# A change to a kernel

A Trainium2 kernel in raw Bass. Each change is traced through the code before it is run; then its result is given, and at the end why.

## The inputs

From the reference program:

~~~python
kernel_name = 'mk_seq_postln_d1_jaxref_r4_2d740a'
_drawn_inputs = setup_inputs
def setup_inputs(seed: int=0):
    np.random.seed(seed)
    _w = jnp.asarray
    def _L0_attn_setup():
        import jax, jax.numpy as jnp
        import numpy as np
        B, T, C = (2, 512, 512)
        NH, NKV, HD = (16, 8, 64)
        SOFTCAP = 50.0
        ROPE_BASE = 10000.0
        def _rotate_half(x):
            x1, x2 = (x[..., :x.shape[-1] // 2], x[..., x.shape[-1] // 2:])
            return jnp.concatenate((-x2, x1), axis=-1)
        def _rope_cos_sin(t, head_dim, dtype):
            inv_freq = 1.0 / ROPE_BASE ** (jnp.arange(0, head_dim, 2, dtype=jnp.int32).astype(jnp.float32) / head_dim)
            pos = jnp.arange(t, dtype=jnp.float32)
            freqs = pos[:, None] * inv_freq[None, :]
            emb = jnp.concatenate((freqs, freqs), axis=-1)
            return (jnp.cos(emb).astype(dtype)[None, None], jnp.sin(emb).astype(dtype)[None, None])
        key = jax.random.key(seed)
        ks = jax.random.split(key, 5)
        s = 0.02
        return {'X': jax.random.normal(ks[0], (B, T, C), dtype=jnp.float32), 'Wq': jax.random.normal(ks[1], (C, NH * HD), dtype=jnp.float32) * s, 'Wk': jax.random.normal(ks[2], (C, NKV * HD), dtype=jnp.float32) * s, 'Wv': jax.random.normal(ks[3], (C, NKV * HD), dtype=jnp.float32) * s, 'Wo': jax.random.normal(ks[4], (NH * HD, C), dtype=jnp.float32) * s}
    _L0_attn_in = _L0_attn_setup()
    def _L0_ffn_setup():
        import jax, jax.numpy as jnp
        import numpy as np
        EPS = 1e-07
        def per_token_quant_int8(x, eps=EPS):
            absmax = jnp.max(jnp.abs(x), axis=-1, keepdims=True)
            scale = jnp.maximum(absmax, eps) / 127.0
            q = jnp.clip(jnp.round(x / scale), -128, 127).astype(jnp.int8)
            return (q, scale)
        key = jax.random.key(seed)
        k1, k2, k3, k4 = jax.random.split(key, 4)
        B, S, IN, OUT = (4, 1024, 512, 512)
        x = jax.random.normal(k1, (B, S, IN), dtype=jnp.float32)
        weight = jax.random.randint(k2, (OUT, IN), -127, 128, dtype=jnp.int32).astype(jnp.int8)
        w_scale = jax.random.uniform(k3, (OUT, 1), dtype=jnp.float32) * 0.01 + 0.0001
        bias = jax.random.normal(k4, (OUT,), dtype=jnp.float32)
        return {'x': x, 'weight': weight, 'w_scale': w_scale, 'bias': bias}
    _L0_ffn_in = _L0_ffn_setup()
    _d = {'L0_attn_X': _L0_attn_in['X'], 'L0_attn_Wq': _L0_attn_in['Wq'], 'L0_attn_Wk': _L0_attn_in['Wk'], 'L0_attn_Wv': _L0_attn_in['Wv'], 'L0_attn_Wo': _L0_attn_in['Wo'], 'L0_ffn_weight': _L0_ffn_in['weight'], 'L0_ffn_w_scale': _L0_ffn_in['w_scale'], 'L0_ffn_bias': _L0_ffn_in['bias']}
    _x0 = _d['L0_attn_X']
    _d['L0_attn_X'] = jax.random.normal(jax.random.fold_in(jax.random.key(seed), 1), (4, 1024, 512), dtype=_x0.dtype)
    del _x0
    return _d
def setup_inputs(seed=0):
    import zlib
    import numpy as np
    out = dict(_drawn_inputs(seed))
    spreads = {}
    factors = {'L0_attn_Wq': 8.0, 'L0_attn_Wk': 8.0}
    for name, (base, spread) in spreads.items():
        noise = np.random.default_rng([zlib.crc32(name.encode()), seed]).standard_normal(out[name].shape)
        drawn = base * np.exp(spread * noise) if base else spread * noise
        out[name] = jnp.asarray(drawn.astype(out[name].dtype))
    for name, factor in factors.items():
        out[name] = (out[name] * factor).astype(out[name].dtype)
    return out
~~~

## The kernel

This version passes the check below. Parts that the changes do not touch are left out, as marked.

~~~python
from contextlib import ExitStack
import numpy as np
import concourse.bass as bass
from concourse import mybir
ALU = mybir.AluOpType
ACT = mybir.ActivationFunctionType
F32 = mybir.dt.float32
F32R = mybir.dt.float32r
BF16 = mybir.dt.bfloat16
F16 = mybir.dt.float16
I8 = mybir.dt.int8
I32 = mybir.dt.int32
AX_X = mybir.AxisListType.X
P = 128
NH, NKV, HD = 16, 8, 64
SOFTCAP = 50.0
SCORE_SCALE = 256.0 ** -0.5
ROPE_BASE = 10000.0
QUANT_EPS, LN_EPS = 1e-7, 1e-5
ROUND = 12582912.0
def attention_block(
    nc: bass.Bass,
# ... lines 23 to 34 left out
):
    B, T, C = X.shape
    NT = T // P
    KC = C // P
    REP = NH // NKV
    KO = NH * HD // P
    G = 4
    GQ = T // G
    HT = T // 2
    UB = 4
    U = UB * B
    XU = 4
    XW = T // XU
    ONE = HD
    VJ = HD + 1
    V_LO = NKV * VJ
    VW = V_LO + NKV * HD
    assert (T, C, REP, HD, KC, NT) == (1024, 512, 2, 64, 4, 8)
    def whole(c):
        return [[(c, kt)] for kt in range(2 * c + 1)]
    SCORE_BANKS = whole(0) + [[(0, 1), (1, 3)]] + whole(1) + whole(2) + [[(2, 5), (3, 7)]] + whole(3)
    NS = len(SCORE_BANKS) // 2
    NB = NKV * NS
    def strips(s):
        found = []
        for i in range(2):
            for n, (c, kt) in enumerate(SCORE_BANKS[2 * s + i]):
                late = kt == 2 * c + 1
                found.append((c, kt, i * 512 + n * GQ, c * GQ + late * P, P if late else GQ))
        return found
    def diagonals(s):
        found = []
        for i in range(2):
            for n, (c, kt) in enumerate(SCORE_BANKS[2 * s + i]):
                if kt == 2 * c:
                    found.append((i * 512, 2, GQ))
                elif kt == 2 * c + 1 and n == 0:
                    found.append((i * 512, 4, P))
        return found
    LAST_TILE = [max(s for s in range(NS) if any(f[0] == c for f in strips(s))) for c in range(G)]
    MASKS = [len(diagonals(s)) for s in range(NS)]
    LAG = 3
    PRING = LAG + 1
    HRING = LAG
    XRING = 2
    FRING = 3
    YRING = 3
    UW = 3 * 2 * KC * P
    w_scratch = nc.dram_tensor("w_scratch", [P, UB * UW], F32, kind="Internal").ap()
    wv_scratch = nc.dram_tensor("wv_scratch", [P, 2 * KC * C], F32, kind="Internal").ap()
    wo_scratch = nc.dram_tensor("wo_scratch", [P, 2 * KO * C], F32, kind="Internal").ap()
    y_scratch = nc.dram_tensor("y_scratch", [G, VJ, KO, REP * GQ], F32, kind="Internal").ap()
    r_scratch = nc.dram_tensor("r_scratch", [2, G, KO * REP * GQ], F32, kind="Internal").ap()
# ... lines 88 to 90 left out
    with ExitStack() as ctx:
        place = {}
        def sb(name, shape, dt=F32):
            place[name] = (nc.sbuf_base + 31) // 32 * 32
            return ctx.enter_context(nc.sbuf_tensor(name, shape, dt))
        def over(name, base, shape, dt, skip=0):
            return nc.alloc_sbuf_tensor_at(name, shape, dt, offset=place[base] + skip)
        def sem(name):
            return ctx.enter_context(nc.semaphore(name))
        KB = 1024
# ... lines 101 to 113 left out
        bias = over("bias", "w_ring", [P, C], F32, skip=14 * KB)
# ... lines 115 to 120 left out
        q16 = over("q16", "prob_hi", [P, C], BF16, skip=4 * C)
        q16T = over("q16T", "prob_hi", [P, KC, P], BF16, skip=6 * C)
# ... lines 123 to 151 left out
        rstd = sb("rstd", [P, 2])
        shift = sb("shift", [P, 2])
        minus_half = sb("minus_half", [P, 1])
        round_up = sb("round_up", [P, 1])
        round_down = sb("round_down", [P, 1])
# ... lines 157 to 159 left out
        inv_scale = sb("inv_scale", [P, 1])
        blocks = probs[:, :, :].rearrange("p a (h c) -> p (a h) c", h=2)
        FFN_BLOCK = (2, 4, 5)
        q_big = blocks[:, 3, :]
        ps = ctx.enter_context(nc.psum_tensor("ps", [P, 8, 512], F32))
        SPREAD_BANK, PV_BANK, PROJ_BANK = 2, 4, 6
        scores = ps[:, 0:4, :].rearrange("p (a h) c -> p a (h c)", a=2)
        q16_ps = ps[:, PV_BANK, 0:C // 2].bitcast(BF16)
        def ffn_ps(b, t):
            return ps[:, t - NT + 2, :] if b == B - 1 and t >= NT - 2 else ps[:, PV_BANK + 1, :]
# ... lines 170 to 240 left out
        y_hi_done = sem("y_hi_done")
        y_lo_done = sem("y_lo_done")
        o_done = sem("o_done")
        x1_done = sem("x1_done")
        stat1 = sem("stat1")
        mv1 = sem("mv1")
        veps1 = sem("veps1")
        rstd1 = sem("rstd1")
        shift1 = sem("shift1")
        z_done = sem("z_done")
        amax_done = sem("amax_done")
        floor_done = sem("floor_done")
        inv_done = sem("inv_done")
        q_big_done = sem("q_big_done")
        q_done = sem("q_done")
        q_turned = sem("q_turned")
        qT_ready = sem("qT_ready")
        acc_done = sem("acc_done")
        scaled = sem("scaled")
        biased = sem("biased")
        x2_done = sem("x2_done")
        stat2 = sem("stat2")
        mv2 = sem("mv2")
        veps2 = sem("veps2")
        rstd2 = sem("rstd2")
        shift2 = sem("shift2")
        normed = sem("normed")
        wait_passed = sem("wait_passed")
        def rows_upto(b, t):
            return b * NT + t + 1
        def parts_upto(b, u):
            return b * XU + u + 1
        def chunks_upto(m, x):
            return 3 * m + x + 1
        def scores_upto(b, g):
            return b * NB + g + 1
        def groups_upto(b, j, c):
            return (b * NKV + j) * G + c + 1
        def masks_upto(b, g):
            j, s = divmod(g, NS)
            return (b * NKV + j) * sum(MASKS) + sum(MASKS[:s + 1])
        def stores_upto(b, t):
            s = t % FRING
            return 16 * (b * len(range(s, NT, FRING)) + t // FRING + 1)
        def k_puts_upto(m):
            return 32 * (m // 2 + 1)
        def q_puts_upto(m):
            return 64 * (m // 2 + 1)
        def divs_upto(b, c):
            return b * G + c + 1
        def bias_upto(b):
            return 16 * (min(b, B - 2) + 1)
        def unit_scored(m):
            return scores_upto(m // UB, (m % UB + 1) * 2 * NS - 1)
        def place_of(m, x):
            return (3 * m + x) % 2
        def chunk_work(m, x):
            return early[:, :, :] if (m, x) == (0, 2) else work[:, place_of(m, x), :, :]
        def chunk_parts(m, x):
            return early_r[:, :, :] if (m, x) == (0, 2) else work_r[:, place_of(m, x), :, :]
        def wait_put(eng, m, x):
            for i in range(2):
                if x == 0:
                    eng.wait_ge(k_put[m % 2][i], k_puts_upto(m))
                else:
                    eng.wait_ge(q_put[m % 2][x - 1][i], q_puts_upto(m))
        def prob_place(g):
            return (g + 3) % PRING
        def hi_place(g):
            return (g + 2) % HRING
        def y_place(t):
            return (t + 1) % YRING
        def ring_upto(b, t, ring):
            return 16 * (b * len(range(t % ring, NT, ring)) + t // ring + 1)
        def between(m, x):
            return m == 0
        def chunk_bank(m, x):
            return (0, 2, PV_BANK)[x] if between(m, x) else PROJ_BANK
        def v_bank(b, t):
            return (PROJ_BANK + t % 2) if b == 0 or t < 2 or t >= NT - 2 else t % 2
        def rows_at(t):
            return 32 * (t % 2)
        def spread_bank(b, t):
            return PROJ_BANK if (b, t) == (B - 1, 0) else SPREAD_BANK
        def row_tile(t):
            return z[:, t % 2, :] if t % 4 >= 2 else blocks[:, t % 4, :]
        def ffn_tile(t):
            return last_tiles[:, t % 2, :] if t >= NT - 2 else blocks[:, FFN_BLOCK[t % FRING], :]
        def chunk_at(b, u, s, steps):
            m = UB * b + u + 1
            if s in steps and m < U and not between(m, steps.index(s)):
                return m, steps.index(s)
            return None
        def turns(b, u, *steps):
            return tuple(s + (2, 1, 1)[x] for x, s in enumerate(steps)) if u == UB - 1 else \
                tuple(s + 1 for s in steps) if b >= 1 and u == 0 else steps
        def at_end(b, u, s):
            return b >= 1 and u == 0 and s < 2
        def part_at(u, s):
            return {(2, 15): 0, (2, 16): 1, (2, 17): 2, (3, 0): 3}.get((u, s))
        def group_in(b, g):
            if g <= LAG:
                return None
            j, s = divmod(g - LAG - 1, NS)
            return (j, LAST_TILE.index(s)) if s in LAST_TILE else None
        def v_high(t):
            return v[:, t, 0:V_LO].rearrange("p (j e) -> p j e", e=VJ)[:, :, 0:HD]
        def raw_q_half(m, x):
            raw = raw_q1 if m else raw_q0
            return raw[:, :, :].rearrange("p k (h x d) -> p k h x d", x=2, d=HD // 2)[:, :, :, x, :]
        def raw_k_half(m, x):
            raw = raw_k1 if m else raw_k0
            return raw[:, :, :].rearrange("p k (h x d) -> p k h x d", x=2, d=HD // 2)[:, :, :, x, :]
        def k_half(w, x):
            return w_ring[:, 0, w, :, x * HD:(x + 1) * HD].rearrange("p k (h d) -> p k h d", h=2)
        def q_half(w, x):
            return w_ring[:, 1 + x, w, :, :].rearrange("p k (h d) -> p k h d", h=4)
        def put(eng, m, x):
            eng.wait_ge(rope_lo, chunks_upto(m, x))
            if m == 0:
                eng.wait_ge(wk_lo_done, 1)
                eng.wait_ge(wq_lo_done, 1)
            if m == 1:
                eng.wait_ge(wo_stored, 32)
            if m >= 2:
                eng.wait_ge(scored, unit_scored(m - 2))
            if m % UB == 1 and m > 1:
                eng.wait_ge(o_done, rows_upto(m // UB - 1, NT - 1))
            buf = qk[:, m % 2, :, :, :]
            parts = chunk_parts(m, x).bitcast(F32)
            for i in range(2):
                if x == 0:
                    for half in range(2):
                        src = parts[64 * half + 32 * i:64 * half + 32 * (i + 1)].rearrange("p a t -> p (a t)")
                        eng.dma_start(buf[64 * half:64 * (half + 1), i, 2:4, :].rearrange("p a t -> p (a t)").bitcast(F32),
                                      src.unsqueeze(1).broadcast_to([32, 2, 2 * T])).then_inc(k_put[m % 2][i], 16)
                else:
                    cols = slice((x - 1) * HT, x * HT)
                    for r in range(REP):
                        h = REP * i + r
                        for half in range(2):
                            eng.dma_start(buf[64 * half:64 * (half + 1), i, r, cols].bitcast(F32),
                                          parts[32 * h:32 * (h + 1), :, half * HT:(half + 1) * HT]
                                          ).then_inc(q_put[m % 2][x - 1][i], 16)
        def load_wo_lo(eng):
            eng.dma_start(wo[:, 1, :, :].rearrange("p k n -> p (k n)").bitcast(F32),
                          wo_scratch[:, KO * C:2 * KO * C]).then_inc(wo_lo_loaded, 16)
        block = ctx.enter_context(nc.Block())
        @block.sync
        def _(sp):
            def load_x_turned(b, u):
                sp.dma_start(x_raw[:, :, u * XW:(u + 1) * XW], x_cols[b, u]).then_inc(xT_loaded[u], 16)
            def load_x(b, t):
                if t >= XRING:
                    sp.wait_ge(x1_done, rows_upto(b, t - XRING))
                sp.dma_start(x_in[:, t % XRING, :], x_rows[b, t]).then_inc(x_loaded[t % XRING], 16)
            def load_y(b, t):
                if t >= YRING:
                    sp.wait_ge(o_done, rows_upto(b, t - YRING))
                for h in range(REP):
                    n0 = h * GQ + t % 2 * P
                    sp.dma_start(y_raw[h * HD:(h + 1) * HD, y_place(t), :, :], y_scratch[t // 2, 0:HD, :, n0:n0 + P]
                                 ).then_inc(y_loaded[t % YRING], 16)
            def load_div(b, c):
                n = groups_upto(b, NKV - 1, c)
                sp.wait_ge(sums_put[0], 16 * ((n + 1) // 2))
                sp.wait_ge(sums_put[1], 16 * (n // 2))
                sp.dma_start(div[:, c, :], y_scratch[c, ONE].rearrange("j n -> (j n)").rearrange("(p n) -> p n", p=P)
                             ).then_inc(div_loaded[c], 16)
            def store_inverse(b, c):
                sp.wait_ge(inverse_lo, divs_upto(b, c))
                for part in range(2):
                    sp.dma_start(r_scratch[part, c].rearrange("(p n) -> p n", p=P),
                                 inverse[:, part, :].bitcast(F32)).then_inc(div_stored[c], 16)
            def load_rows(b, t):
                sp.wait_ge(div_stored[t // 2], 32 * (b + 1))
                if t < 2:
                    sp.wait_ge(rows_clear, b + 1)
                else:
                    sp.wait_ge(rows_spread, rows_upto(b, t // 2 * 2 - 1))
                for part in range(2):
                    r0 = rows_at(t) + REP * part
                    sp.dma_start(rows[r0:r0 + REP, :].rearrange("h (k n) -> h k n", k=KO).bitcast(F32),
                                 r_scratch[part, t // 2].rearrange("(k h t n) -> t h k n", k=KO, h=REP, t=2)[t % 2]
                                 ).then_inc(rows_loaded[t % 2], 16)
            def ask_wk(m):
                if m >= 1:
                    sp.wait_ge(wk_hi_done, m)
                if m >= 2:
                    sp.wait_ge(wq_lo_done, m)
                sp.dma_start((raw_k1 if m else raw_k0)[:, :, :],
                             Wk.rearrange("(k p) n -> p k n", p=P)[:, :, m * P:(m + 1) * P]).then_inc(wk_raw_in, 16)
            def ask_wq(m):
                if m >= 1:
                    sp.wait_ge(wk_lo_done, m + 1)
                    sp.wait_ge(wq_hi_done, m)
                sp.dma_start((raw_q1 if m else raw_q0)[:, :, :],
                             Wq.rearrange("(k p) n -> p k n", p=P)[:, :, 2 * m * P:2 * (m + 1) * P]
                             ).then_inc(wq_raw_in, 16)
            def keep_wk(m):
                sp.wait_ge(wk_lo_done, m + 1)
                sp.dma_start(w_scratch[:, m * UW:m * UW + UW // 3],
                             w_ring[:, 0, :, :, :].rearrange("p w k n -> p (w k n)").bitcast(F32)).then_inc(wk_kept, 16)
            def keep_wq(m):
                sp.wait_ge(wq_lo_done, m + 1)
                sp.dma_start(w_scratch[:, m * UW + UW // 3:(m + 1) * UW],
                             w_ring[:, 1:3, :, :, :].rearrange("p x w k n -> p (x w k n)").bitcast(F32)
                             ).then_inc(wq_kept, 16)
            def load_wk(m):
                u = m % UB
                if m < 2 * UB:
                    sp.wait_ge(wk_kept, 16 * UB)
                sp.dma_start(w_ring[:, 0, :, :, :].rearrange("p w k n -> p (w k n)").bitcast(F32),
                             w_scratch[:, u * UW:u * UW + UW // 3]).then_inc(wk_loaded, 16)
            def load_wq(m):
                u = m % UB
                if m < 2 * UB:
                    sp.wait_ge(wq_kept, 16 * UB)
                sp.dma_start(w_ring[:, 1:3, :, :, :].rearrange("p x w k n -> p (x w k n)").bitcast(F32),
                             w_scratch[:, u * UW + UW // 3:(u + 1) * UW]).then_inc(wq_loaded, 16)
            def load_wv(b, part):
                if b == 1:
                    sp.wait_ge(wv_stored, 16)
                    sp.wait_ge(wq_lo_done, UB)
                else:
                    sp.wait_ge(x2_done, rows_upto(b - 2, NT - 1))
                cols = slice(part * KC * C // 2, (part + 1) * KC * C // 2)
                sp.dma_start(w_v[:, :, :, :].rearrange("p w k n -> p (w k n)")[:, cols].bitcast(F32),
                             wv_scratch[:, cols]).then_inc(wv_loaded, 16)
            def put_sums(b, j, c):
                n = groups_upto(b, j, c)
                slot = (n - 1) % 2
                sp.wait_ge(sums_kept, n)
                if b >= 1 and (j, c) == (0, 0):
                    for s in range(YRING):
                        sp.wait_ge(y_loaded[s], 2 * ring_upto(b - 1, NT - 1 - (NT - 1 - s) % YRING, YRING))
                    for d in div_loaded:
                        sp.wait_ge(d, 16 * b)
                sp.dma_start(y_scratch[c, :, j, :], sums[0:VJ, slot, :]).then_inc(sums_put[slot], 16)
            load_x_turned(0, 0)
            for n in range(2):
                ks = slice(n * KC // 2, (n + 1) * KC // 2)
                sp.dma_start(raw_v[:, ks, :], Wv.rearrange("(k p) n -> p k n", p=P)[:, ks, :]).then_inc(wv_raw_in[n], 16)
            load_x_turned(0, 1)
            ask_wk(0)
# ... lines 486 to 514 left out
            for b in range(B):
# ... lines 516 to 599 left out
                for t in range(NT):
# ... lines 601 to 609 left out
                    if t == 1 and b + 1 < B:
                        sp.wait_ge(v_summed, rows_upto(b + 1, NT - 1))
                        sp.dma_start(w_scale[:, :], ffn_w_scale.rearrange("n a -> (a n)").partition_broadcast(P)
                                     ).then_inc(w_scale_loaded, 16)
                        sp.dma_start(bias[:, :], ffn_bias.partition_broadcast(P)).then_inc(bias_loaded, 16)
                        load_wk(UB * b + UB + 1)
                        load_wq(UB * b + UB + 1)
        @block.tensor
        def _(pe):
# ... lines 619 to 669 left out
            def turn_tables():
                pe.wait_ge(const_made, 3)
                pe.wait_ge(tables_spread, 1)
                for n, bank in enumerate((PV_BANK, 2)):
                    for t in range(NT):
                        mm = nc.tensor.transpose(ps[:, bank + t // 4, t % 4 * P:(t % 4 + 1) * P],
                                                 tables[:, n, t, :, :].rearrange("p r d -> p (r d)"), ident[:, :])
                    mm.then_inc(tables_turned, 1)
# ... lines 678 to 701 left out
            def weigh(b, g):
# ... lines 703 to 707 left out
                for c, kt, col, q0, w in strips(s):
                    first = (c, kt) == ((c, 0) if c % 2 == 0 else (c, 2 * c + 1))
                    if first and (j, c) == (0, 0) and b >= 1:
                        pe.wait_ge(qT_ready, rows_upto(b - 1, NT - 1))
                    if first and (j, c) == (0, 1) and b >= 1:
                        pe.wait_ge(scaled, rows_upto(b - 1, NT - 1))
# ... lines 714 to 754 left out
                    if t >= 2:
                        pe.wait_ge(x1_done, rows_upto(b, t - 2))
                    elif b + 1 < B:
                        pe.wait_ge(v_lo_done, rows_upto(b + 1, NT - 2 + t))
                    else:
                        pe.wait_ge(proj_read, chunks_upto(U - 1, 2))
                if t == 0 and lo == 2 * KO:
                    pe.wait_ge(wo_lo_loaded, b * 16 + 16)
                for n, (k, a, w) in list(enumerate(products))[lo:hi]:
                    mm = nc.tensor.matmul(bank, (y_lo[:, y_place(t), k, :] if a else y_hi[t % 2][:, k, :]),
                                          wo[:, w, k, :], start=(n == 0), stop=(n == 3 * KO - 1))
                if hi == 3 * KO:
                    mm.then_inc(o_done, 1)
            def turn_q(b, t):
                pe.wait_ge(q_done, rows_upto(b, t))
                if t == 0:
                    pe.wait_ge(sums_kept, groups_upto(b, NKV - 1, G - 1))
                for k in range(KC):
                    mm = nc.tensor.transpose(q16_ps[:, k * P:(k + 1) * P], q16[:, k * P:(k + 1) * P], ident16[:, :])
                mm.then_inc(q_turned, 1)
            def linear(b, t):
                pe.wait_ge(qT_ready, rows_upto(b, t))
                if t == 0:
                    pe.wait_ge(ffn_cast, 1)
                if t >= 1 and not (b == B - 1 and t >= NT - 2):
                    pe.wait_ge(scaled, rows_upto(b, t - 1))
                for k in range(KC):
                    mm = nc.tensor.matmul(ffn_ps(b, t), q16T[:, k, :], ffn_wT[:, k, :], start=(k == 0), stop=(k == KC - 1))
                mm.then_inc(acc_done, 1)
            for t in range(3):
                project_v(0, t)
            turn_tables()
            project(0, 0, 0, 24)
            project(0, 1, 0, 24)
            project_v(0, 3)
            project_v(0, 4)
            project(0, 2, 0, 24)
            for t in range(5, NT):
# ... lines 793 to 851 left out
        def _(act):
            def split_x(b, u):
                act.wait_ge(xT_loaded[u], b * 16 + 16)
                cols = slice(u * XW, (u + 1) * XW)
                nc.scalar.activation(xT[:, 0, :, cols], x_raw[:, :, cols], ACT.Copy).then_inc(xT_hi, 1)
            def split_wk(m):
                act.wait_ge(wk_raw_in, 16 * (m + 1))
                if m:
                    act.wait_ge(projected, chunks_upto(m - 1, 0))
                    act.wait_ge(wk_kept, 16 * m)
                nc.scalar.activation(k_half(0, 0), raw_k_half(m, 0), ACT.Copy)
                nc.scalar.activation(k_half(0, 1), raw_k_half(m, 1), ACT.Copy).then_inc(wk_hi_done, 1)
            def split_wq(m):
                act.wait_ge(wq_raw_in, 16 * (m + 1))
                if m:
                    act.wait_ge(projected, chunks_upto(m - 1, 2))
                    act.wait_ge(wq_kept, 16 * m)
                nc.scalar.activation(q_half(0, 0), raw_q_half(m, 0), ACT.Copy)
                nc.scalar.activation(q_half(0, 1), raw_q_half(m, 1), ACT.Copy).then_inc(wq_hi_done, 1)
            def split_wo(n):
                if n == 0:
                    act.wait_ge(wo_raw_in, 16)
                rows = slice(2 * n, 2 * n + 2)
                nc.scalar.activation(wo[:, 0, rows, :], wo_raw[:, rows, :], ACT.Copy).then_inc(wo_hi_done, 1)
            def round_v(b, t):
                act.wait_ge(v_summed, rows_upto(b, t))
                if b >= 1 and t == 0:
                    act.wait_ge(pv_done, scores_upto(b - 1, NB - 1))
                nc.scalar.activation(v_high(t), ps[:, v_bank(b, t), :].rearrange("p (j d) -> p j d", j=NKV),
                                     ACT.Copy).then_inc(v_hi_done, 1)
            def keep_tables():
                for n, (table, bank) in enumerate(((cosT, PV_BANK), (sinT, 2))):
                    act.wait_ge(tables_turned, n + 1)
                    nc.scalar.activation(table[:, :], ps[:, bank:bank + 2, :].rearrange("p a c -> p (a c)"),
                                         ACT.Copy).then_inc(tables_kept, 1)
            def round_rope(m, x):
                act.wait_ge(rotated, chunks_upto(m, x))
                nc.scalar.activation(chunk_parts(m, x)[:, 1, :], chunk_work(m, x)[:, 0, :], ACT.Copy).then_inc(rope_hi, 1)
            def cap(b, g):
                act.wait_ge(scored, scores_upto(b, g))
# ... lines 892 to 904 left out
            def exponent(b, g):
                act.wait_ge(capped, scores_upto(b, g))
                nc.scalar.activation(probs[:, prob_place(g), :], probs[:, prob_place(g), :], ACT.Exp,
                                     scale=SOFTCAP).then_inc(exped, 1)
            def round_first(b):
                act.wait_ge(masked, masks_upto(b, 0))
                act.wait_ge(o_done, rows_upto(b - 1, NT - 1))
                act.wait_ge(rounded, scores_upto(b - 1, NB - 1))
                nc.scalar.activation(prob_hi[:, hi_place(0), :], probs[:, prob_place(0), :], ACT.Copy).then_inc(rounded, 1)
            def keep_sums(b, j, c):
                n = groups_upto(b, j, c)
                slot = (n - 1) % 2
                act.wait_ge(pv_done, scores_upto(b, j * NS + LAST_TILE[c]))
                if n > 2:
                    act.wait_ge(sums_put[slot], 16 * ((n - 1) // 2))
                elif n == 1:
                    act.wait_ge(ffn_cast, 1)
                    act.wait_ge(tables_spread, 1)
                if b >= 1 and j == 0 and c < 2:
                    act.wait_ge(x1_done, rows_upto(b - 1, NT - 1))
                nc.scalar.activation(sums[0:VJ, slot, :], ps[0:VJ, PV_BANK + c % 2, :], ACT.Copy).then_inc(sums_kept, 1)
            def round_y(b, t):
                act.wait_ge(y_scaled, rows_upto(b, t))
                if t >= 2:
                    act.wait_ge(o_done, rows_upto(b, t - 2))
                else:
                    act.wait_ge(pv_done, scores_upto(b, NB - 4 + t))
                nc.scalar.activation(y_hi[t % 2][:, :, :], y_raw[:, y_place(t), :, :], ACT.Copy).then_inc(y_hi_done, 1)
            def norm1(b, t):
                act.wait_ge(shift1, rows_upto(b, t))
                nc.scalar.activation(row_tile(t), row_tile(t), ACT.Identity, bias=shift[:, 0:1],
                                     scale=rstd[:, 0:1]).then_inc(z_done, 1)
            def quantise(b, t):
                act.wait_ge(inv_done, rows_upto(b, t))
                if (b, t) == (0, 0):
                    act.wait_ge(rounds_set, 2)
                nc.scalar.activation(q_big, row_tile(t), ACT.Identity, bias=round_up[:, 0:1],
                                     scale=inv_scale[:, 0:1]).then_inc(q_big_done, 1)
                act.wait_ge(q_big_done, rows_upto(b, t))
                if t >= 1:
                    act.wait_ge(q_turned, rows_upto(b, t - 1))
                nc.scalar.activation(q16[:, :], q_big, ACT.Identity, bias=round_down[:, 0:1]).then_inc(q_done, 1)
            def norm2(b, t):
                act.wait_ge(shift2, rows_upto(b, t))
                nc.scalar.activation(ffn_tile(t), ffn_tile(t), ACT.Identity,
                                     bias=shift[:, 1:2], scale=rstd[:, 1:2]).then_inc(normed, 1)
            def store(b, t):
                act.wait_ge(normed, rows_upto(b, t))
                act.dma_start(out_rows[b, t], ffn_tile(t)).then_inc(out_stored[t % FRING], 16)
            def keep_q(b, t):
                act.wait_ge(q_turned, rows_upto(b, t))
                nc.scalar.activation(q16T[:, :, :].rearrange("p k n -> p (k n)"), q16_ps, ACT.Copy).then_inc(qT_ready, 1)
            split_x(0, 0)
            for n in range(2):
                act.wait_ge(wv_raw_in[n], 16)
                ks = slice(n * KC // 2, (n + 1) * KC // 2)
                nc.scalar.activation(w_v0[:, 0, ks, :], raw_v[:, ks, :], ACT.Copy).then_inc(wv_hi_done, 1)
            split_x(0, 1)
            split_wk(0)
            split_x(0, 2)
            round_v(0, 0)
            split_x(0, 3)
            round_v(0, 1)
            split_wq(0)
            round_v(0, 2)
            keep_tables()
            split_wo(0)
# ... lines 972 to 1065 left out
        def _(dve):
            def split_x(b, u):
                dve.wait_ge(xT_hi, parts_upto(b, u))
                cols = slice(u * XW, (u + 1) * XW)
                nc.vector.tensor_tensor(xT[:, 1, :, cols], x_raw[:, :, cols],
                                        xT[:, 0, :, cols].bitcast(F32), ALU.subtract).then_inc(xT_lo, 1)
            def split_v(b, t):
                dve.wait_ge(v_hi_done, rows_upto(b, t))
                nc.vector.tensor_tensor(v[:, t, V_LO:VW].rearrange("p (j d) -> p j d", j=NKV),
                                        ps[:, v_bank(b, t), :].rearrange("p (j d) -> p j d", j=NKV),
                                        v_high(t).bitcast(F32), ALU.subtract).then_inc(v_lo_done, 1)
            def rope_read(m, x):
                if x == 0:
                    turn_keys(m, 0)
                    turn_keys(m, 1)
                else:
                    turn_queries(m, x)
# ... lines 1083 to 1096 left out
            def rope_work(m, x):
                return [chunk_work(m, x)[:, n, :].rearrange("p (a c) -> p a c", a=2) for n in range(2)]
            def turn_keys(m, step):
# ... lines 1100 to 1107 left out
                else:
                    nc.vector.tensor_tensor(crossed[HD:P], halves[0:HD], sin_k[HD:P], ALU.mult).then_inc(proj_read, 1)
                    dve.wait_ge(proj_read, chunks_upto(m, 0))
                    nc.vector.tensor_tensor(turned, turned, crossed, ALU.add).then_inc(rotated, 1)
            def turn_queries(m, x):
                rope_ready(m, x)
# ... lines 1114 to 1119 left out
                nc.vector.tensor_tensor(turned, halves, cos_q, ALU.mult)
                nc.vector.tensor_tensor(crossed, swapped, sin_q, ALU.mult).then_inc(proj_read, 1)
                dve.wait_ge(proj_read, chunks_upto(m, x))
                nc.vector.tensor_tensor(turned[:, 0, :], turned[:, 0, :], crossed[:, 0, :], ALU.subtract)
                nc.vector.tensor_tensor(turned[:, 1, :], turned[:, 1, :], crossed[:, 1, :],
                                        ALU.add).then_inc(rotated, 1)
            def rope_low(m, x):
                dve.wait_ge(rope_hi, chunks_upto(m, x))
                parts = chunk_parts(m, x)
                nc.vector.tensor_tensor(parts[:, 0, :], chunk_work(m, x)[:, 0, :], parts[:, 1, :].bitcast(F32),
                                        ALU.subtract).then_inc(rope_lo, 1)
# ... lines 1131 to 1145 left out
            def low_probs(b, g):
                dve.wait_ge(rounded, scores_upto(b, g))
                nc.vector.tensor_tensor(prob_lo[:, prob_place(g), :], probs[:, prob_place(g), :],
                                        prob_hi[:, hi_place(g), :].bitcast(F32), ALU.subtract).then_inc(low_done, 1)
            def probs_of(b, g):
                round_probs(b, g)
                low_probs(b, g)
            def clear_rows(b):
                last = min(UB * b + UB, U - 1)
                for x in range(3):
                    if place_of(last, x) == 0:
                        wait_put(dve, last, x)
                nc.vector.memset(rows[:, :].bitcast(F32), 0.0).then_inc(rows_clear, 1)
            def invert(b, c):
                dve.wait_ge(div_loaded[c], 16 * (b + 1))
                nc.vector.reciprocal(div[:, c, :], div[:, c, :]).then_inc(inverse_done, 1)
                dve.wait_ge(inverse_done, divs_upto(b, c))
                if divs_upto(b, c) > 1:
                    before = divs_upto(b, c) - 2
                    dve.wait_ge(div_stored[before % G], 32 * (before // G + 1))
                nc.vector.tensor_copy(inverse[:, 0, :], div[:, c, :]).then_inc(inverse_hi, 1)
                dve.wait_ge(inverse_hi, divs_upto(b, c))
                nc.vector.tensor_tensor(inverse[:, 1, :], div[:, c, :], inverse[:, 0, :].bitcast(F32),
                                        ALU.subtract).then_inc(inverse_lo, 1)
            def scale_y(b, t):
                dve.wait_ge(rows_spread, rows_upto(b, t))
                dve.wait_ge(y_loaded[t % YRING], 2 * ring_upto(b, t, YRING))
                row = y_raw[:, y_place(t), :, :].rearrange("p k n -> p (k n)")
                nc.vector.tensor_tensor(row, ps[:, spread_bank(b, t):spread_bank(b, t) + 2, :].rearrange("p a c -> p (a c)"), row,
                                        ALU.mult).then_inc(y_scaled, 1)
            def residual1(b, t):
                dve.wait_ge(o_done, rows_upto(b, t))
# ... lines 1178 to 1180 left out
                nc.vector.tensor_tensor(row_tile(t), ps[:, PROJ_BANK + t % 2, :], x_in[:, t % XRING, :],
                                        ALU.add).then_inc(x1_done, 1)
                dve.wait_ge(x1_done, rows_upto(b, t))
                if t >= 1:
                    dve.wait_ge(shift1, rows_upto(b, t - 1))
                nc.vector.bn_stats(stats[:, 0, :], row_tile(t)).then_inc(stat1, 1)
                dve.wait_ge(stat1, rows_upto(b, t))
                dve.sem_inc(wait_passed, 1)
                nc.vector.bn_aggr(mv[:, 0, :], stats[:, 0, :]).then_inc(mv1, 1)
            def shift_by(b, t, n, rstd_done, done):
                dve.wait_ge(rstd_done, rows_upto(b, t))
                nc.vector.tensor_scalar(shift[:, n:n + 1], mv[:, n, 0:1], rstd[:, n:n + 1], -1.0, ALU.mult,
                                        ALU.mult).then_inc(done, 1)
            def find_scale(b, t):
                dve.wait_ge(z_done, rows_upto(b, t))
                if t >= 1:
                    dve.wait_ge(q_big_done, rows_upto(b, t - 1))
                if t >= 4:
                    dve.wait_ge(scaled, rows_upto(b, t - 4))
                nc.vector.tensor_reduce(amax[:, 0:1], row_tile(t), AX_X, ALU.max,
                                        apply_absolute_value=True).then_inc(amax_done, 1)
                dve.wait_ge(amax_done, rows_upto(b, t))
                nc.vector.tensor_scalar(in_scale[:, t % 4:t % 4 + 1], amax[:, 0:1], QUANT_EPS, 1.0 / 127.0,
                                        ALU.max, ALU.mult).then_inc(floor_done, 1)
                dve.wait_ge(floor_done, rows_upto(b, t))
                nc.vector.reciprocal(inv_scale[:, :], in_scale[:, t % 4:t % 4 + 1]).then_inc(inv_done, 1)
            def rescale(b, t):
                dve.wait_ge(acc_done, rows_upto(b, t))
                if t == 0:
                    dve.wait_ge(w_scale_loaded, bias_upto(b))
                if t >= NT - 2:
                    dve.wait_ge(rows_spread, rows_upto(b, NT - 1))
                elif t >= FRING:
                    dve.wait_ge(out_stored[t % FRING], stores_upto(b, t - FRING))
                nc.vector.scalar_tensor_tensor(out=ffn_tile(t), in0=ffn_ps(b, t),
                                               scalar=in_scale[:, t % 4:t % 4 + 1], in1=w_scale[:, :],
                                               op0=ALU.mult, op1=ALU.mult).then_inc(scaled, 1)
            def stats2(b, t):
                dve.wait_ge(x2_done, rows_upto(b, t))
                if t >= 1:
                    dve.wait_ge(shift2, rows_upto(b, t - 1))
                nc.vector.bn_stats(stats[:, 1, :], ffn_tile(t)).then_inc(stat2, 1)
                dve.wait_ge(stat2, rows_upto(b, t))
                dve.sem_inc(wait_passed, 1)
                nc.vector.bn_aggr(mv[:, 1, :], stats[:, 1, :]).then_inc(mv2, 1)
            def residual2(b, t):
                dve.wait_ge(scaled, rows_upto(b, t))
                dve.wait_ge(bias_loaded, bias_upto(b))
                dve.wait_ge(x2_done, rows_upto(b, t - 1))
                nc.vector.tensor_tensor(f16[:, :], ffn_tile(t), bias[:, :], ALU.add).then_inc(biased, 1)
                dve.wait_ge(biased, rows_upto(b, t))
                nc.vector.tensor_tensor(ffn_tile(t), f16[:, :], row_tile(t), ALU.add).then_inc(x2_done, 1)
            def norm2(b, t):
                dve.wait_ge(shift2, rows_upto(b, t))
                dve.wait_ge(normed, rows_upto(b, t - 1))
                nc.vector.tensor_scalar(ffn_tile(t), ffn_tile(t), rstd[:, 1:2], shift[:, 1:2], ALU.mult, ALU.add
                                        ).then_inc(normed, 1)
            dve.wait_ge(spread_made, 2)
            dve.wait_ge(spread_clear, 1)
            nc.vector.tensor_copy(spread[0:REP, 0, :], spread_f32[0:REP, :]).then_inc(spread_set, 1)
            dve.wait_ge(const_made, 3)
            nc.vector.tensor_copy(v[:, :, 0:V_LO].rearrange("p t (j e) -> p t j e", e=VJ)[:, :, :, ONE:VJ],
                                  one[:, :].unsqueeze(1).unsqueeze(1).broadcast_to([P, NT, NKV, 1])
                                  ).then_inc(ones_set, 1)
            split_x(0, 0)
            for n in range(2):
                dve.wait_ge(wv_hi_done, n + 1)
                ks = slice(n * KC // 2, (n + 1) * KC // 2)
                nc.vector.tensor_tensor(w_v0[:, 1, ks, :], raw_v[:, ks, :], w_v0[:, 0, ks, :].bitcast(F32),
                                        ALU.subtract).then_inc(wv_lo_done, 1)
            split_x(0, 1)
# ... lines 1252 to 1268 left out
            for b in range(B):
# ... lines 1270 to 1307 left out
                for t in range(1, NT):
# ... lines 1309 to 1313 left out
                    if t >= 3:
                        rescale(b, t - 3)
                    shift_by(b, t - 1, 0, rstd1, shift1)
                    if t + 1 < NT:
                        scale_y(b, t + 1)
# ... lines 1319 to 1322 left out
                if more:
                    shift_by(b, NT - 4, 1, rstd2, shift2)
                    rescale(b, NT - 3)
                    shift_by(b, NT - 1, 0, rstd1, shift1)
                    find_scale(b, NT - 1)
                    stats2(b, NT - 3)
                    rescale(b, NT - 2)
                    shift_by(b, NT - 3, 1, rstd2, shift2)
                    residual2(b, NT - 2)
                    low_probs(b + 1, 0)
                    rescale(b, NT - 1)
                    stats2(b, NT - 2)
                    probs_of(b + 1, 1)
                    residual2(b, NT - 1)
                    shift_by(b, NT - 2, 1, rstd2, shift2)
                else:
                    shift_by(b, NT - 4, 1, rstd2, shift2)
                    rescale(b, NT - 3)
                    shift_by(b, NT - 1, 0, rstd1, shift1)
                    find_scale(b, NT - 1)
                    rescale(b, NT - 2)
                    stats2(b, NT - 3)
                    residual2(b, NT - 2)
                    shift_by(b, NT - 3, 1, rstd2, shift2)
                    stats2(b, NT - 2)
                    rescale(b, NT - 1)
                    residual2(b, NT - 1)
                    shift_by(b, NT - 2, 1, rstd2, shift2)
                    stats2(b, NT - 1)
                    shift_by(b, NT - 1, 1, rstd2, shift2)
                    norm2(b, NT - 1)
        @block.gpsimd
        def _(pool):
            def split_wk(m):
                pool.wait_ge(wk_hi_done, m + 1)
                nc.gpsimd.tensor_tensor(k_half(1, 0), raw_k_half(m, 0), k_half(0, 0).bitcast(F32), ALU.subtract)
                nc.gpsimd.tensor_tensor(k_half(1, 1), raw_k_half(m, 1), k_half(0, 1).bitcast(F32), ALU.subtract
                                        ).then_inc(wk_lo_done, 1)
            def split_wq(m):
                pool.wait_ge(wq_hi_done, m + 1)
                nc.gpsimd.tensor_tensor(q_half(1, 0), raw_q_half(m, 0), q_half(0, 0).bitcast(F32), ALU.subtract)
                nc.gpsimd.tensor_tensor(q_half(1, 1), raw_q_half(m, 1), q_half(0, 1).bitcast(F32), ALU.subtract
                                        ).then_inc(wq_lo_done, 1)
            def split_wo(n):
                pool.wait_ge(wo_hi_done, n + 1)
                rows = slice(2 * n, 2 * n + 2)
                nc.gpsimd.tensor_tensor(wo[:, 1, rows, :], wo_raw[:, rows, :], wo[:, 0, rows, :].bitcast(F32),
                                        ALU.subtract).then_inc(wo_lo_done, 1)
            def mask(b, g):
                if not MASKS[g % NS]:
                    return
                pool.wait_ge(exped, scores_upto(b, g))
                pool.sem_inc(wait_passed, 1)
                for col, n, step in diagonals(g % NS):
                    view = probs[:, prob_place(g), col:col + P]
                    diag = bass.AP(tensor=view.tensor, offset=view.offset,
                                   ap=[[PRING * T, P], [step, n], [1, P]])
                    nc.gpsimd.affine_select(out=diag, in_=diag, compare_op=ALU.is_ge, fill=0.0, base=0,
                                            pattern=[[0, n], [1, P]], channel_multiplier=-1
                                            ).then_inc(masked, 1)
            def split_y(b, t):
                pool.wait_ge(y_hi_done, rows_upto(b, t))
                nc.gpsimd.tensor_tensor(y_lo[:, y_place(t), :, :], y_raw[:, y_place(t), :, :],
                                        y_hi[t % 2][:, :, :].bitcast(F32), ALU.subtract).then_inc(y_lo_done, 1)
            def inverse_std(b, t, n, mv_done, eps_done, done, used):
                pool.wait_ge(mv_done, rows_upto(b, t))
                if t >= 1:
                    pool.wait_ge(used, rows_upto(b, t - 1))
                nc.gpsimd.tensor_tensor(veps[:, n:n + 1], mv[:, n, 1:2], eps[:, :], ALU.add).then_inc(eps_done, 1)
                pool.wait_ge(eps_done, rows_upto(b, t))
                nc.gpsimd.tensor_tensor(rstd[:, n:n + 1], veps[:, n:n + 1], minus_half[:, :],
                                        ALU.pow).then_inc(done, 1)
            def residual2(b, t):
                pool.wait_ge(scaled, rows_upto(b, t))
                if t == 0:
                    pool.wait_ge(bias_loaded, bias_upto(b))
                if t >= 1:
                    pool.wait_ge(x2_done, rows_upto(b, t - 1))
                nc.gpsimd.tensor_tensor(f16[:, :], ffn_tile(t), bias[:, :], ALU.add).then_inc(biased, 1)
                pool.wait_ge(biased, rows_upto(b, t))
                nc.gpsimd.tensor_tensor(ffn_tile(t), f16[:, :], row_tile(t), ALU.add).then_inc(x2_done, 1)
            nc.gpsimd.memset(minus_half[:, :], -0.5).then_inc(const_zero, 1)
            nc.gpsimd.memset(eps[:, :], LN_EPS).then_inc(const_zero, 1)
            nc.gpsimd.memset(round_up[:, :], ROUND).then_inc(rounds_set, 1)
            nc.gpsimd.memset(round_down[:, :], -ROUND).then_inc(rounds_set, 1)
            nc.gpsimd.memset(ident[:, :], 0.0).then_inc(const_zero, 1)
            nc.gpsimd.memset(ident16[:, :], 0.0).then_inc(const_zero, 1)
# ... lines 1410 to 1467 left out
_INS = ["L0_attn_X", "L0_attn_Wq", "L0_attn_Wk", "L0_attn_Wv", "L0_attn_Wo", "L0_ffn_weight",
        "L0_ffn_w_scale", "L0_ffn_bias"]
def rope_tables(T):
    inv_freq = (1.0 / np.float32(ROPE_BASE) ** (np.arange(0, HD, 2, dtype=np.float32) / np.float32(HD))
                ).astype(np.float32)
    angle = (np.arange(T, dtype=np.float32)[:, None] * inv_freq[None, :]).astype(np.float32)
    sine = np.sin(angle).astype(np.float32)
    return np.cos(angle).astype(np.float32), sine
def kernel(**inputs):
# ... lines 1477 to 1481 left out
    X = arrays.pop("L0_attn_X")
    arrays = {"X": X, "X_T": np.ascontiguousarray(X.transpose(0, 2, 1)), **arrays}
    B, T, C = X.shape
    arrays["rope_cos"], arrays["rope_sin"] = rope_tables(T)
    args = [nc.dram_tensor(name, a.shape, mybir.dt.from_np(a.dtype), kind="ExternalInput").ap()
            for name, a in arrays.items()]
    result = nc.dram_tensor("result", (B, T, C), F32, kind="ExternalOutput").ap()
# ... lines 1489 to 1492 left out
~~~

## The check

Each version is built for the chip and then run in the instruction-level simulator with its race detector on. The run must end, and the outputs must be finite and agree with the reference within bounds. A version can fail by a data race, a semaphore race, a deadlock, NaN or inf, wrong values, a read of memory that it has not written, or a refusal by the build. The simulator fills memory that was never written with NaN and refuses most reads of bytes that still belong to an earlier tile.

## Change 1, to the kernel above

~~~diff
--- before.py
+++ after.py
@@ -253,6 +253,10 @@
         inv_done = sem("inv_done")
         q_big_done = sem("q_big_done")
         q_done = sem("q_done")
+        z_half = sem("z_half")
+        q_big_half = sem("q_big_half")
+        q_half_done = sem("q_half_done")
+        qT_half = sem("qT_half")
         q_turned = sem("q_turned")
         qT_ready = sem("qT_ready")
         acc_done = sem("acc_done")
@@ -355,6 +359,10 @@
             return w_ring[:, 0, w, :, x * HD:(x + 1) * HD].rearrange("p k (h d) -> p k h d", h=2)
         def q_half(w, x):
             return w_ring[:, 1 + x, w, :, :].rearrange("p k (h d) -> p k h d", h=4)
+        def very_last(b, t):
+            return (b, t) == (B - 1, NT - 1)
+        def act_cols(b, t):
+            return slice(0, C // 2 if very_last(b, t) else C)
         def put(eng, m, x):
             eng.wait_ge(rope_lo, chunks_upto(m, x))
             if m == 0:
@@ -767,6 +775,8 @@
                     mm.then_inc(o_done, 1)
             def turn_q(b, t):
                 pe.wait_ge(q_done, rows_upto(b, t))
+                if very_last(b, t):
+                    pe.wait_ge(q_half_done, 1)
                 if t == 0:
                     pe.wait_ge(sums_kept, groups_upto(b, NKV - 1, G - 1))
                 for k in range(KC):
@@ -774,6 +784,8 @@
                 mm.then_inc(q_turned, 1)
             def linear(b, t):
                 pe.wait_ge(qT_ready, rows_upto(b, t))
+                if very_last(b, t):
+                    pe.wait_ge(qT_half, 1)
                 if t == 0:
                     pe.wait_ge(ffn_cast, 1)
                 if t >= 1 and not (b == B - 1 and t >= NT - 2):
@@ -932,18 +944,20 @@
                 nc.scalar.activation(y_hi[t % 2][:, :, :], y_raw[:, y_place(t), :, :], ACT.Copy).then_inc(y_hi_done, 1)
             def norm1(b, t):
                 act.wait_ge(shift1, rows_upto(b, t))
-                nc.scalar.activation(row_tile(t), row_tile(t), ACT.Identity, bias=shift[:, 0:1],
+                cols = act_cols(b, t)
+                nc.scalar.activation(row_tile(t)[:, cols], row_tile(t)[:, cols], ACT.Identity, bias=shift[:, 0:1],
                                      scale=rstd[:, 0:1]).then_inc(z_done, 1)
             def quantise(b, t):
                 act.wait_ge(inv_done, rows_upto(b, t))
                 if (b, t) == (0, 0):
                     act.wait_ge(rounds_set, 2)
-                nc.scalar.activation(q_big, row_tile(t), ACT.Identity, bias=round_up[:, 0:1],
+                cols = act_cols(b, t)
+                nc.scalar.activation(q_big[:, cols], row_tile(t)[:, cols], ACT.Identity, bias=round_up[:, 0:1],
                                      scale=inv_scale[:, 0:1]).then_inc(q_big_done, 1)
                 act.wait_ge(q_big_done, rows_upto(b, t))
                 if t >= 1:
                     act.wait_ge(q_turned, rows_upto(b, t - 1))
-                nc.scalar.activation(q16[:, :], q_big, ACT.Identity, bias=round_down[:, 0:1]).then_inc(q_done, 1)
+                nc.scalar.activation(q16[:, cols], q_big[:, cols], ACT.Identity, bias=round_down[:, 0:1]).then_inc(q_done, 1)
             def norm2(b, t):
                 act.wait_ge(shift2, rows_upto(b, t))
                 nc.scalar.activation(ffn_tile(t), ffn_tile(t), ACT.Identity,
@@ -953,7 +967,9 @@
                 act.dma_start(out_rows[b, t], ffn_tile(t)).then_inc(out_stored[t % FRING], 16)
             def keep_q(b, t):
                 act.wait_ge(q_turned, rows_upto(b, t))
-                nc.scalar.activation(q16T[:, :, :].rearrange("p k n -> p (k n)"), q16_ps, ACT.Copy).then_inc(qT_ready, 1)
+                ks = slice(0, KC // 2 if very_last(b, t) else KC)
+                nc.scalar.activation(q16T[:, ks, :].rearrange("p k n -> p (k n)"), q16_ps[:, 0:ks.stop * P], ACT.Copy
+                                     ).then_inc(qT_ready, 1)
             split_x(0, 0)
             for n in range(2):
                 act.wait_ge(wv_raw_in[n], 16)
@@ -1230,6 +1246,24 @@
                 nc.vector.tensor_tensor(f16[:, :], ffn_tile(t), bias[:, :], ALU.add).then_inc(biased, 1)
                 dve.wait_ge(biased, rows_upto(b, t))
                 nc.vector.tensor_tensor(ffn_tile(t), f16[:, :], row_tile(t), ALU.add).then_inc(x2_done, 1)
+            def half_norm1(b, t):
+                dve.wait_ge(shift1, rows_upto(b, t))
+                half = row_tile(t)[:, C // 2:C]
+                nc.vector.tensor_scalar(half, half, rstd[:, 0:1], shift[:, 0:1], ALU.mult, ALU.add).then_inc(z_half, 1)
+                dve.wait_ge(z_half, 1)
+            def half_quantise(b, t):
+                dve.wait_ge(inv_done, rows_upto(b, t))
+                dve.wait_ge(q_done, rows_upto(b, t - 1))
+                nc.vector.tensor_scalar(q_big[:, C // 2:C], row_tile(t)[:, C // 2:C], inv_scale[:, 0:1], ROUND,
+                                        ALU.mult, ALU.add).then_inc(q_big_half, 1)
+                dve.wait_ge(q_big_half, 1)
+                dve.wait_ge(q_turned, rows_upto(b, t - 1))
+                nc.vector.tensor_scalar(q16[:, C // 2:C], q_big[:, C // 2:C], -ROUND, 1.0, ALU.add, ALU.mult
+                                        ).then_inc(q_half_done, 1)
+            def half_keep_q(b, t):
+                dve.wait_ge(q_turned, rows_upto(b, t))
+                nc.vector.tensor_copy(q16T[:, KC // 2:KC, :].rearrange("p k n -> p (k n)"), q16_ps[:, KC // 2 * P:KC * P]
+                                      ).then_inc(qT_half, 1)
             def norm2(b, t):
                 dve.wait_ge(shift2, rows_upto(b, t))
                 dve.wait_ge(normed, rows_upto(b, t - 1))
@@ -1339,8 +1373,11 @@
                     shift_by(b, NT - 4, 1, rstd2, shift2)
                     rescale(b, NT - 3)
                     shift_by(b, NT - 1, 0, rstd1, shift1)
+                    half_norm1(b, NT - 1)
                     find_scale(b, NT - 1)
+                    half_quantise(b, NT - 1)
                     rescale(b, NT - 2)
+                    half_keep_q(b, NT - 1)
                     stats2(b, NT - 3)
                     residual2(b, NT - 2)
                     shift_by(b, NT - 3, 1, rstd2, shift2)
~~~

### Trace

1. Hunks in order.
 - Four semaphores are added: z_half, q_big_half, q_half_done, qT_half.
 - `very_last` is true only for b=B-1=3, t=NT-1=7. `act_cols` gives columns 0:256 there and 0:512 elsewhere.
 - `turn_q` gains a wait on q_half_done. `linear` gains a wait on qT_half.
 - `norm1` and `quantise` narrow row_tile, q_big and q16 to `cols`.
 - `keep_q` narrows to q16T[:, 0:2] and q16_ps[:, 0:256] on the last tile.
 - VectorE gains `half_norm1`, `half_quantise` and `half_keep_q` for columns 256:512.
 - In the final else branch the three calls are placed around `find_scale(b, NT - 1)` and `rescale(b, NT - 2)`.

2. Are the names and slices sound? For (3,7), C // 2 = 256 and KC // 2 = 2. q16T[:, 0:2, :] flattens to [128, 256], against q16_ps[:, 0:256]. q16T[:, 2:4, :] flattens to [128, 256], against q16_ps[:, 256:512]. For any other tile ks.stop = 4, so the slice is 0:512, the old extent. The helpers stand in the enclosing function, before the engine blocks. There are four more semaphores against the 256 on the core, of which some are reserved; part of the list is left out, so the total cannot be formed.

3. half_norm1. row_tile(7): 7 % 4 = 3, so it is z[:, 1, :]. `residual1(3,7)` writes the row on VectorE and waits x1_done before bn_stats; `dve.wait_ge(stat1, ...)` then confirms that bn_stats finished reading. `half_norm1` waits shift1 to 32. The rstd it reads was waited for in `shift_by` through rstd1. ScalarE writes columns 0:256, VectorE columns 256:512, so the bytes are disjoint. The operation is x*rstd + shift with two pointer scalars, both fp32, which suits the engine and matches the arithmetic of `norm2`.

4. Does find_scale see both halves? It waits z_done to 32 for ScalarE's half. The VectorE half is closed by `dve.wait_ge(z_half, 1)`, whose only increment is the one before it. The later `residual2(3,7)` is also on VectorE, so it inherits both waits.

5. half_quantise inputs. inv_done = 32 comes from the reciprocal in find_scale, and the wait orders inv_scale. q_big[:, 256:512] was last read by ScalarE in quantise(3,6); `dve.wait_ge(q_done, rows_upto(b, t - 1))`, value 31, covers that read. q_big is blocks[:, 3, :]; row tiles use blocks 0 and 1 and FFN tiles use 2, 4 and 5, so no printed tile map shares it.

6. half_quantise output. q16[:, 256:512] was last read by the transposes of tile 6, covered by q_turned ≥ 31. The read of q_big follows the wait on q_big_half. Values: z*inv + 12582912 leaves an integer offset in fp32, then subtraction of ROUND and times 1.0 gives an integer of magnitude at most 127, exact in bf16. ScalarE's affine rounds once, VectorE may round the product first. Could that change values? Only at a near tie, by one quantisation step, which is small against a result made of 512 products.

7. turn_q(3,7). It waits q_done = 32 and q_half_done = 1, so both writers of q16 are ordered before the transposes. The four transposes write q16_ps, and the last one increments q_turned to 32. TensorE matmuls complete in program order, so 32 means that all four landed.

8. Can VectorE block for ever? Its order is shift_by(7), half_norm1, find_scale, half_quantise, rescale(6), half_keep_q, stats2(5), and so on. half_quantise needs q_done 31 and q_turned 31, which rest on inv_done 31, issued earlier. rescale(6) needs acc_done 31; `linear` waits no `scaled` at t = 6 in the last batch. half_keep_q needs q_turned 32, thus quantise(3,7) on ScalarE. If ScalarE issued norm2(3,5) before that quantise there would be a cycle, since shift2 for tile 5 now comes after half_keep_q. The tail order of ScalarE and TensorE is left out, so this is neither shown nor assumed.

9. q16T write side. linear(3,6) read q16T; rescale(6) waited acc_done 31 before half_keep_q on the same queue. linear(3,7) waits qT_ready 32 and qT_half 1. The halves are disjoint in SBUF and both are finished before the matmuls read them. That closes the SBUF side.

10. PSUM side of the evacuation. q16_ps is `ps[:, PV_BANK, 0:C // 2].bitcast(BF16)`: bank 4, 256 fp32 words, 1 KiB of the 2 KiB bank, partitions 0 to 127. ScalarE reads bf16 columns 0:256, which are bytes 0 to 511. VectorE reads 256:512, bytes 512 to 1023. Both readers therefore use the same bank in all four quadrants.

11. Does anything order these two reads? ScalarE: `act.wait_ge(q_turned, rows_upto(b, t))`, value 32, then the activation increments qT_ready. VectorE: `dve.wait_ge(q_turned, rows_upto(b, t))`, the same 32, then tensor_copy increments qT_half. half_keep_q does not wait qT_ready, and keep_q does not wait qT_half. rescale(6) comes earlier on VectorE and rests on acc_done 31, which comes before q_turned 32 if tile 7 is turned after linear(3,6); it gives no edge after keep_q(3,7). So one increment releases both reads. Before the change only ScalarE read this bank here.

12. Is read against read harmless? The Trainium skill's page "PSUM — Partial Sum Buffer" says no. ScalarE and VectorE accesses to one bank × quadrant at the same time raise PSUM_COLLISION, reads against reads included and disjoint columns included, and colliding readers mostly get wrong data. The columns being disjoint does not help.

13. Do they overlap in time? Both wait for the same event. VectorE has only rescale(6) ahead, which should be finished by the time quantise, the transposes and q_turned of tile 7 are through. By the skill's ScalarE page, a 256-element ACTIVATE with immediates takes about 186 + 213 ns, and the VectorE read starts in the same window. Overlap is the expected schedule unless ScalarE is held by unseen work, and no dependency forbids it.

14. Other neighbours. rescale(6) reads bank 0 and linear(3,7) writes bank 1, so neither touches bank 4. Operand legality: the VectorE PSUM read is one bf16 tensor input at byte 512, aligned, with an SBUF output. That is allowed.

15. Weighing. The SBUF halves, counts and arithmetic close. The unseen ScalarE order leaves a small chance of deadlock. The fault that the printed lines show is the unordered ScalarE and VectorE read of bank 4 after q_turned 32. It is expected to be reported as a PSUM bank conflict. The remaining doubt is whether the detector counts two reads; if it does not, the version should pass.

Verdict before the run: it fails with a data race (chance of passing: 42 in 100).

### Result

The version failed with a data race.

~~~text
PsumBankConflict: PSUM bank conflict (core 0): Activation READ(ps) and the earlier DVE READ(ps) both use PSUM bank 4, partitions 0-31, and nothing orders them: the earlier instruction is DVE instruction #1307 and engine Activation is only synchronized with DVE instructions through #1305.
Prior Instruction I-14325 : DVE TensorCopy wait:S[q_turned]>=32 out=[dt.bfloat16@q16T_64_set+256:[[512, 128], [1, 256]]] in=[dt.bfloat16@ps_set+4352:[[8192, 128], [1, 256]]]  update:S[qT_half]++1
Current Instruction I-11088 : ACT Activation wait:S[q_turned]>=32 out=[dt.bfloat16@q16T_64_set:[[512, 128], [1, 256]]] in=[dt.bfloat16@ps_set+4096:[[8192, 128], [1, 256]], 0, 1, 0] func=ActivationFunctionType.Copy  update:S[qT_ready]++1
~~~

## Trying a fix

Step 11 found this: `half_keep_q`'s read (DVE #1307, `update:S[qT_half]++1`) and `keep_q`'s read both wait only `q_turned` ≥ 32 and share bank 4. Activation is synchronized with DVE only through #1305. `keep_q` must wait `qT_half` on the last tile, before its activation.

~~~diff
--- before.py
+++ after.py
@@ -968,4 +968,6 @@
             def keep_q(b, t):
                 act.wait_ge(q_turned, rows_upto(b, t))
+                if very_last(b, t):
+                    act.wait_ge(qT_half, 1)
                 ks = slice(0, KC // 2 if very_last(b, t) else KC)
                 nc.scalar.activation(q16T[:, ks, :].rearrange("p k n -> p (k n)"), q16_ps[:, 0:ks.stop * P], ACT.Copy
~~~

`qT_half` rises once, when VectorE's copy is complete, so ScalarE's read of bank 4 comes after it. VectorE reaches that copy through `rescale(3, 6)` and `q_turned` 32, neither of which needs `keep_q(3, 7)`, so the wait should close no cycle. `linear` already waits for both halves. What remains is a fault in the unseen tail orders or a value near a rounding tie, both unlikely. Chance of passing: 90 in 100.

The patched version passed the check.

The run confirms that one wait on `qT_half` in `keep_q` orders the bank 4 reads and closes no cycle; the patched version was not run on a chip. It cures the fault and keeps every split of the change. It gives up the overlap of the two copies: ScalarE's half now starts after VectorE's, and so also behind `rescale(3, 6)`. The `qT_half` wait in `linear` is now implied by `qT_ready` 32.

## Why change 1 failed

The deciding rule is in the Trainium skill's page on PSUM: two different engines may not access one bank × quadrant at once, two reads and disjoint columns included. Before the change `keep_q` alone read `q16_ps`, so no second engine read the bank in this evacuation; TensorE's transposes do write it, but `q_turned` orders them before the read.

A chip would be harmed if the reads overlap, as the shared release makes likely (not run): the page measured `PSUM_COLLISION` and mostly wrong data for colliding ScalarE and VectorE reads.

The trace in hindsight. The forecast was right, and by the reported cause. Steps 10 to 12 decided it, and they hold: same bank, same release, reads counted. Step 8 rested on left-out ScalarE and TensorE order; the patched version keeps `half_keep_q` where it stood and its run ended, so the cycle feared there does not exist. Step 13's timing on unseen neighbours is a guess, though the missing edge is not. The result settles step 15's doubt: the detector counts two reads. The patched version also keeps `half_norm1` and `half_quantise`, so step 6's rounding question stayed within the check.

To carry over. When one engine's PSUM evacuation is split between ScalarE and VectorE, check that the halves lie in different banks or quadrants or that a semaphore orders them; disjoint columns of one bank do not suffice even for two reads.
